# A change to a kernel

A Trainium2 kernel in raw Bass for eight cores. Each change is traced through the code before it is run; then its result is given, and at the end why.

## The inputs

From the reference program:

~~~python
kernel_name = 'mk_seq_postln_d1_jaxref_2048_4ccf0b'
~~~

The reference program's inputs, by name, type and shape, before any split over the cores:

~~~text
L0_attn_hidden_states: float32 [1, 8192, 2048]
L0_attn_wq: float32 [2048, 2048]
L0_attn_bq: float32 [2048]
L0_attn_wk: float32 [2048, 2048]
L0_attn_bk: float32 [2048]
L0_attn_wv: float32 [2048, 2048]
L0_attn_bv: float32 [2048]
L0_attn_wo: float32 [2048, 2048]
L0_attn_bo: float32 [2048]
L0_ffn_w_up: float32 [4096, 2048]
L0_ffn_w_down: float32 [2048, 4096]
~~~

## The kernel

This version passes the check below. Parts that the changes do not touch are left out, as marked.

~~~python
import math
import contextlib
import numpy as np
import concourse.bass as bass
import concourse.mybir as mybir
from concourse.ap import AP
from concourse.bass_utils import run_bass_kernel_spmd
F32 = mybir.dt.float32
BF16 = mybir.dt.bfloat16
F16 = mybir.dt.float16
F8 = mybir.dt.float8e4
AX = mybir.AluOpType
ACT = mybir.ActivationFunctionType
AXL = mybir.AxisListType
S, D, DF = 8192, 2048, 4096
NH, NCORES = 16, 8
T, NT = 1024, 8
NQ = 104
NWIN, QW, KW = 13, 8, 80
GW = NWIN * 128
NCH, NFCH = 16, 32
# ... lines 22 to 26 left out
RND = 12582912.0
# ... lines 28 to 30 left out
NXR = 64
XRW = 1792
NREST = 4 * XRW
OWN0 = 7 * 128
NPAIR = 64
class Sig:
    def __init__(self, sem, name, marks):
        self.sem, self.name, self.n = sem, name, 0
        self.marks, self.seen = marks, {}
    def up(self, inst, key=None, by=1):
        inst.then_inc(self.sem, by)
        self.n += by
        if key is not None:
            self.seen[key] = self.n
        return inst
    def dma(self, inst, key=None):
        return self.up(inst, key, 16)
# ... lines 48 to 64 left out
def _stage(inputs):
# ... lines 66 to 94 left out
    for c in range(NCORES):
# ... lines 96 to 105 left out
        for h in range(NH):
            for i in range(QW):
                for j in range(10 * i, 10 * i + 10):
                    mask[h * QW + i, 0, j] = ISQD
                    slot = (NWIN - 1) * QW + i
                    if slot < nq and q0 + (NWIN - 1) * KW + j < S:
# ... lines 112 to 115 left out
        m["xt_own"] = np.ascontiguousarray(
            own.reshape(NT, 128, NCH, 128).transpose(0, 3, 2, 1)
            .reshape(NT, 128, D))
        m["xr"] = np.ascontiguousarray(
            xr.reshape(4, XRW, NCH, 128).transpose(2, 0, 3, 1)
            .reshape(NXR, 128, XRW))
# ... lines 122 to 137 left out
def build_program(marks):
# ... lines 139 to 144 left out
    xto_d = din("xt_own", [NT, 128, D])
    xr_d = din("xr", [NXR, 128, XRW])
# ... lines 147 to 153 left out
    wup_d = din("wup", [NFCH, 128, D])
    wdn_d = din("wdn", [NFCH, 128, D])
# ... lines 156 to 158 left out
    bo_d = din("bo", [1, D])
# ... lines 160 to 166 left out
    with contextlib.ExitStack() as stk:
        ent = stk.enter_context
        def sig(name):
            s = Sig(ent(nc.semaphore(name)), name, marks)
            sigs.append(s)
            return s
        mem = ent(nc.sbuf_tensor("mem", [128, 53184], F32))
        pb = [ent(nc.psum_tensor(f"pb{i}", [128, 512], F32)) for i in range(8)]
        def at(off, cols, dt=F32):
            n = cols * {F32: 4, BF16: 2, F16: 2, F8: 1}[dt] // 4
            v = mem.ap()[:, off // 4: off // 4 + n]
            return v if dt == F32 else v.bitcast(dt)
        R1, R2, R3, R4, R5, R6 = (106496, 131072, 159744, 186368, 193024,
                                  199680)
        gsb = at(0, NCH * GW)
        wsl = [at(R1 + 8192 * i, D) for i in range(3)]
        raw = [at(R2 + 8192 * i, D) for i in range(3)]
        xpart = at(R6 + 5952, NXR)
        wpart = at(R6 + 6208, NWIN * NCH)
        xqt = at(R3, NCH * NQ)
        qsb = at(R3 + 6656, D)
        bqb = at(R3 + 14848, D)
        gsl = [at(8192 * i, D) for i in range(13)]
        rsl = [at(R3 + 8192 * i, D) for i in range(3)]
        xwt = [at(155648 + 5120 * i, NCH * KW) for i in range(6)] + \
            [at(R1 + 16384, NCH * KW)]
# ... lines 193 to 199 stand in the diff
        abc = at(R5, GW)
        mask = at(R6, 2 * (KW + 1))
        sm = at(R6 + 704, NWIN * (KW + 1))
        diag = at(R4, GW)
        onesb = at(R6 + 4928, 128, BF16)
        hh4 = at(R6 + 5952, 2048, BF16)
        ident = at(R6 + 10048, 128)
        ones = at(R6 + 10560, 128)
        ident16 = at(R6 + 11072, 128, F16)
        bkt = at(R6 + 11328, NH)
        bvt = at(R6 + 11392, NH)
        stats = at(R6 + 11456, 400)
# ... lines 212 to 217 left out
        smax, ssum, sem_, sdinv, sa = (stat(NWIN) for _ in range(5))
        csv = stat(NH)
        xs1, xs2 = stat(NH), stat(NH)
        wtot, wscale, winv, wtmp = (stat(2) for _ in range(4))
        zsq, zvar, zsd, zr, zu, zmx, hk = (stat(NT) for _ in range(7))
        tmp = stat(16)
        ytmp = stat(16)
        ysa, yqa, ysb, yqb = (stat(NT) for _ in range(4))
        o2s = stat(NT)
        negr = stat(1)
        xh = [at((0 if t < 4 else 65536) + t % 4 * 8192, D, BF16)
              for t in range(NT)]
# ... lines 230 to 236 stand in the diff
        q16 = at(114688, D, F16)
        cb = at(118784, 1024)
        sqd = at(186368, D, BF16)
        bh = at(122880, D, BF16)
        bl = at(126976, D, BF16)
        fmh = at(176128, D, BF16)
        fml = at(180224, D, BF16)
        udump = at(190464, D, BF16)
        ddump = at(40960, D, BF16)
        hq = [at(8192 * t, DF, BF16) for t in range(NT)]
        G = [at(65536 + 16384 * i, DF) for i in range(4)]
        upr = [at(155648 + 4096 * i, 2 * D, F8) for i in range(3)]
# ... lines 249 to 251 left out
        rp = [at(184320 + 2048 * i, 512) for i in range(2)]
        HL = 5
        hh = [at(188416 + 2048 * i, 512, BF16) for i in range(HL)]
        hl = [at(188416 + 2048 * i + 1024, 512, BF16) for i in range(HL)]
        dn = [at(65536 + 16384 * i, 8 * D, F8) for i in range(2)]
        yo = [184320, 192512, 155648, 98304, 106496, 114688, 122880, 163840]
        y = [at(o, D) for o in yo]
        mb = at(172032, D)
        ydump = at(180224, D, BF16)
        d_c, d_q, d_bo, d_hh = sig("d_c"), sig("d_q"), sig("d_bo"), sig("d_hh")
        d_bq = sig("d_bq")
        d_wg = [sig(f"d_wg{i}") for i in range(13)]
# ... lines 264 to 276 stand in the diff
        v_y, a_y, p_y = sig("v_y"), sig("a_y"), sig("p_y")
        def bcast_rows(src, n):
            return AP(src.tensor, src.offset, [[0, n], [1, D]])
        slot_sets = {
            "q": [(gsl[i], d_wg[i]) for i in range(13)],
            "k": [(wsl[i], d_ww[i]) for i in range(3)] +
                 [(rsl[i], d_wr[i]) for i in range(3)],
            "v": [(rsl[1], d_wr[1]), (rsl[2], d_wr[2]), (wsl[2], d_ww[2]),
                  (rsl[0], d_wr[0]), (wsl[1], d_ww[1]), (wsl[0], d_ww[0])],
            "o": [(gsl[i], d_wg[i]) for i in range(4, 8)] +
                 [(wsl[i], d_ww[i]) for i in (1, 0, 2)],
        }
# ... lines 289 to 300 left out
        for t in range(2, NT):
            ring("f", t, 4)
            ring("q", t - 2, 2)
        ring("q", NT - 2, 2)
        ring("q", NT - 1, 2)
# ... lines 306 to 323 left out
            if q < 1 or q > 3:
                return []
            a, b = 2 * (q - 1), 2 * (q - 1) + 1
            out = [(a, k) for k in range(9) if k // 2 == s - 2]
            out += [(b, k) for k in range(9) if k == s - 6]
            return out
        def flips_at(m):
            q, s = m // 16, m % 16
            if 1 <= q <= 3 and s in (7, 8):
                return [(2 * (q - 1), 2 * (s - 7) + k) for k in range(2)]
            if 1 <= q <= 3 and s == 15:
                return [(2 * (q - 1) + 1, k) for k in range(2)]
# ... lines 336 to 368 stand in the diff
            [(2, t) for t in range(8)] + [(3, t) for t in range(8)]
        def sync_prog(sp):
            def weight(i):
                src = (wq_d, wk_d, wv_d, wo_d)[i // 16]
                dst, sem = wslot(i)
                sem.dma(sp.dma_start(
                    out=dst[:, :],
                    in_=src[i % 16 * 128:i % 16 * 128 + 128, :]), i)
            d_q.dma(sp.dma_start(out=xqt[:, :], in_=xq_d), "all")
            for i in range(4):
                weight(i)
            d_c.dma(sp.dma_start(out=ident[:, :], in_=ident_d), "id")
            d_c.dma(sp.dma_start(out=bkt[:, :], in_=bk_d))
            d_c.dma(sp.dma_start(out=bvt[:, :], in_=bv_d))
            d_c.dma(sp.dma_start(out=mask[:, :], in_=mask_d), "all")
            for i in range(4, 10):
                weight(i)
            d_bq.dma(sp.dma_start(out=bqb[0:1, :], in_=bq_d), "all")
            for i in range(10, 13):
                weight(i)
            for i in range(13, 16):
                sp.wait_ge(p_at.sem, p_at["w", i - 13])
# ... lines 391 to 393 left out
            sp.wait_ge(p_at.sem, p_at["qt", 3])
            for i in range(19, 22):
                weight(i)
            for i in range(22, 32):
                sp.wait_ge(p_at.sem, p_at["w", i - 6])
                weight(i)
            def keys(w):
                if w >= 7:
                    sp.wait_ge(p_at.sem, p_at["xt", w - 7, 3])
                    sp.wait_ge(v_x.sem, v_x["wr", w - 7])
                else:
                    sp.wait_ge(p_at.sem,
                               p_at["w", (26, 27, 27, 30, 31, 31, 31)[w]])
                k = xtslot(w)
                d_xt[k].dma(sp.dma_start(out=xwt[k][:, :], in_=xwt_d[w]), w)
            for w in range(NWIN):
                keys(w)
            for i, w in ((32, 7), (33, 9), (34, 10), (35, 12)):
                sp.wait_ge(p_at.sem, p_at["xt", w, 3])
                sp.wait_ge(v_x.sem, v_x["wr", w])
                weight(i)
            for i, w in ((36, 11), (37, 12)):
                sp.wait_ge(p_at.sem, p_at["g", w, 3])
                weight(i)
# ... lines 418 to 428 stand in the diff
            sp.wait_ge(v_at.sem, v_at["band"])
            d_bp.dma(sp.dma_start(out=band_park, in_=band[0:NQ, :]), "all")
            for m in range(16):
                sp.wait_ge(a_w.sem, a_w["sgn", 0, 2 * m + 1])
                d_pk[m % 3].dma(sp.dma_start(out=wup_park[m],
                                             in_=uprb[m % 3][:, :]), m)
            for m in range(16, NPAIR):
                sp.wait_ge(p_f.sem, p_f["up", m - 3])
                if m < 19:
                    sp.wait_ge(d_pk[(m - 3) % 3].sem, d_pk[(m - 3) % 3][m - 3])
                sp.wait_ge(d_pk[m % 16 % 3].sem, d_pk[m % 16 % 3][m % 16])
                d_up[m % 3].dma(sp.dma_start(out=uprb[m % 3][:, :],
                                             in_=wup_park[m % 16]), m)
            def own(t):
                d_yi[t].dma(sp.dma_start(
                    out=y[t][:, :], in_=x_own[t * 128:(t + 1) * 128, :]), t)
            sp.wait_ge(p_f.sem, p_f["up", NPAIR - 1])
# ... lines 446 to 457 left out
            sp.wait_ge(d_bp.sem, d_bp["all"])
            d_m.dma(sp.dma_start(out=mb[:, :],
                                 in_=bcast_rows(band_park[NQ - 1:NQ, :], 128)),
                    "all")
            sp.wait_ge(v_y.sem, v_y["m", 6])
            d_m7.dma(sp.dma_start(out=mb[0:NQ, :], in_=band_park))
            d_m7.dma(sp.dma_start(
                out=mb[NQ:128, :],
                in_=bcast_rows(band_park[NQ - 1:NQ, :], 128 - NQ)), "all")
            for t in range(NT):
                sp.wait_ge(v_y.sem, v_y["y", t])
                d_yo.dma(sp.dma_start(out=y_out[t * 128:(t + 1) * 128, :],
                                      in_=y[t][:, :]), t)
            sp.wait_ge(d_yo.sem, d_yo[NT - 1])
        def gpsimd_prog(gp):
            last = {}
            for s in range(NLOAD):
                k = place(s)
                if k in last:
                    sg, key = raw_free(last[k])
# ... lines 478 to 502 stand in the diff
            seen_by = {}
            def claim(b):
                if b in seen_by:
                    s, key = seen_by[b]
                    te.wait_ge(s.sem, s[key])
            te.wait_ge(d_q.sem, d_q["all"])
            for cc in range(NCH):
                wt, sem = wslot(cc)
                te.wait_ge(sem.sem, sem[cc])
                for ns in range(4):
                    mm = te.matmul(
                        pb[ns][0:NQ, :], xqt[:, cc * NQ:(cc + 1) * NQ],
                        wt[:, ns * 512:(ns + 1) * 512],
                        start=(cc == 0), stop=False)
                if cc == NCH - 1:
                    te.wait_ge(v_at.sem, v_at["consts"])
                    te.wait_ge(d_bq.sem, d_bq["all"])
# ... lines 520 to 525 left out
            te.wait_ge(d_c.sem, d_c["all"])
# ... lines 527 to 671 left out
            te.wait_ge(d_bo.sem, d_bo["all"])
            for ns in range(4):
                claim(4 + ns)
                te.matmul(pb[4 + ns][0:NQ, :], ones[0:1, 0:NQ],
                          bob[0:1, ns * 512:(ns + 1) * 512],
# ... lines 677 to 691 left out
            p = p_z
# ... lines 693 to 707 left out
            def meanrow():
                te.wait_ge(a_z.sem, a_z["bf"])
                te.wait_ge(v_z.sem, v_z["bf"])
                for g in range(4):
                    b = bank("m", 0, g)
                    for j in range(4):
                        for ts in range(2):
                            c0 = (4 * g + j) * 128 + NQ
                            mm = te.matmul(
                                pb[b][0:128 - NQ, :],
                                (bh if ts == 0 else bl)[:, c0:c0 + 128 - NQ],
# ... lines 719 to 722 left out
            def hadx(t, g):
                b = bank("f", t, g)
                if g == 0:
                    te.wait_ge(v_z.sem, v_z["xl", t])
                for j in range(4):
                    c0 = (4 * g + j) * 128
                    for src in (xh[t], xl[t]) + ((bh, bl) if t == 7 else ()):
                        mm = te.matmul(
                            pb[b][:, :], src[:, c0:c0 + 128],
                            hh4[:, j * 512:(j + 1) * 512],
                            start=(j == 0 and src is xh[t]),
                            stop=(t == 7 and j == 3 and src is bl))
# ... lines 735 to 766 left out
            te.wait_ge(d_hh.sem, d_hh["all"])
# ... lines 768 to 771 left out
            for t in range(NT):
# ... lines 773 to 776 left out
            flipq(NT - 2)
            wsum(0, 0)
            flipq(NT - 1)
            p = p_f
            def up_proj(m):
# ... lines 782 to 785 left out
                if m < 16:
                    te.wait_ge(a_w.sem, a_w["sgn", 0, 2 * m + 1])
                else:
                    te.wait_ge(d_up[m % 3].sem, d_up[m % 3][m])
                for c in range(2):
                    for cc in range(NCH):
                        c0 = c * D + cc * 128
                        mm = te.matmul(
                            pb[b][:, c * 256:(c + 1) * 256],
                            upr[m % 3][:, c0:c0 + 128],
# ... lines 796 to 799 left out
            def had2(t, g):
# ... lines 801 to 804 left out
                for j in range(4):
                    n, c0 = n0 + j // 2, j % 2 * 256 + t % 2 * 128
                    for ts in range(2):
                        src = (hh if ts == 0 else hl)[n % HL]
                        mm = te.matmul(
                            pb[b][:, :], src[:, c0:c0 + 128],
# ... lines 811 to 835 left out
            for n, (q, t) in enumerate(downs):
# ... lines 837 to 846 left out
                for fc in range(NFCH):
                    if fc % 4 == 0 and t == 0:
                        i = 8 * q + fc // 4
                        te.wait_ge(a_w.sem, a_w["sgn", 1, i])
                    c0 = fc * 512
                    mm = te.matmul(
                        pb[b][:, :], hq[t][:, fc * 128:(fc + 1) * 128],
                        dn[q % 2][:, c0:c0 + 512],
                        start=(fc == 0), stop=(fc == NFCH - 1))
                p_y.up(mm, ("dn", q, t))
                seen_by[b] = (v_y, ("e", q, t))
        def vector_prog(ve):
            v_at.up(ve.memset(ones[:, :], 1.0))
            v_at.up(ve.memset(sm[:, :], 0.0))
            v_at.up(ve.memset(onesb[0:1, :], 1.0))
# ... lines 862 to 871 stand in the diff
                ve.wait_ge(d_xt[k].sem, d_xt[k][w])
                v_x.up(ve.tensor_reduce(
                    wpart[:, w * NCH:(w + 1) * NCH],
                    apx(xwt[k], 0, [[KW, NCH], [1, KW]]), AXL.X,
                    AX.add), ("wr", w))
            add_tiles(0, 17)
            v = v_at
            ve.wait_ge(p_at.sem, p_at["w", 15])
            for ns in range(2):
                c = slice(ns * 512, (ns + 1) * 512)
                v.up(ve.tensor_copy(qsb[0:NQ, c], pb[ns][0:NQ, :]), ("q", ns))
            ve.wait_ge(d_c.sem, d_c["all"])
            v.up(ve.tensor_copy(ident16[:, :], ident[:, :]))
            for k in range(4):
                ve.wait_ge(p_at.sem, p_at["qt", k])
                v.up(ve.tensor_copy(qtt[:, k * 4 * NQ:(k + 1) * 4 * NQ],
                                    pb[4 + k][:, 0:4 * NQ]), ("qt", k))
            for k in range(4):
                ve.wait_ge(p_at.sem, p_at["beta", k])
# ... lines 891 to 895 left out
            def softmax(bi, tiles):
                w0, nb = SBATCH[bi]
                n1 = KW + 1
                full = apx(sm, w0 * n1, [[n1, nb], [1, n1]])
                body = apx(sm, w0 * n1, [[n1, nb], [1, KW]])
                em = apx(sm, w0 * n1 + KW, [[n1, nb]])
                cut = [s[:, w0:w0 + nb] for s in (smax, ssum, sem_, sdinv, sa)]
                ve.wait_ge(v.sem, v.n)
                ve.wait_ge(p_at.sem, p_at["s", w0 + nb - 1])
                n0 = nb - (1 if bi == NB - 1 else 0)
                v.up(ve.tensor_tensor(
                    apx(sm, w0 * n1, [[n1, n0], [1, KW]]),
                    apx(pb[bi % 2].ap(), 0, [[KW, n0], [1, KW]]),
                    apx(mask, 0, [[0, n0], [1, KW]]), AX.mult),
                    ("s", bi) if bi < NB - 1 else None)
                if bi == NB - 1:
                    v.up(ve.tensor_tensor(
                        sm[:, (NWIN - 1) * n1:(NWIN - 1) * n1 + KW],
                        pb[bi % 2][:, (nb - 1) * KW:nb * KW],
                        mask[:, n1:n1 + KW], AX.mult), ("s", bi))
                ve.wait_ge(v.sem, v.n)
                v.up(ve.tensor_reduce(cut[0], full, AXL.X, AX.max))
                ve.wait_ge(v.sem, v.n)
                v.up(ve.tensor_tensor(full, full, apx(smax, w0, [[1, nb], [0, n1]]),
                                      AX.subtract),
                     ("d", bi))
                add_tiles(*tiles)
                ve.wait_ge(a_at.sem, a_at["e", bi])
                v.up(ve.tensor_reduce(cut[1], full, AXL.X, AX.add))
                v.up(ve.tensor_copy(cut[2], em))
                ve.wait_ge(v.sem, v.n)
                v.up(ve.scalar_tensor_tensor(cut[1], cut[2], float(S - n1),
                                             cut[1], AX.mult, AX.add))
                ve.wait_ge(v.sem, v.n)
                v.up(ve.reciprocal(cut[3], cut[1]))
                v.up(ve.tensor_tensor(
                    body, body, apx(sem_, w0, [[1, nb], [0, KW]]),
                    AX.subtract))
                ve.wait_ge(v.sem, v.n)
                v.up(ve.tensor_tensor(cut[4], cut[2], cut[3], AX.mult))
                v.up(ve.tensor_tensor(
# ... lines 937 to 968 stand in the diff
                ve.wait_ge(v.sem, v.n)
                v.up(ve.tensor_tensor(xs1[:, c], xs1[:, c], xs2[:, c],
                                      AX.add))
                ve.wait_ge(v.sem, v.n)
                v.up(ve.tensor_scalar(
                    apx(gsb, 4 * g * GW + (NWIN - 1) * 128 + QW - 1,
                        [[GW, 4], [QW, NH]]),
                    apx(xs1, 4 * g, [[1, 4], [0, NH]]), 1.0 / S, None,
                    AX.mult), ("cs", g))
            ve.wait_ge(v_x.sem, v_x["wr", NWIN - 1])
            v.up(ve.tensor_reduce(
                xs2[:, :], apx(wpart, 0, [[1, NCH], [NCH, NWIN]]), AXL.X,
                AX.add))
            ve.wait_ge(a_at.sem, a_at["g", NWIN - 1, 3])
            colsum(0)
            v.up(ve.tensor_tensor(
                apx(diag, 0, [[128, NWIN], [1, 128]]),
                apx(ident, 0, [[0, NWIN], [1, 128]]),
# ... lines 987 to 993 stand in the diff
                           0.0))
            ve.wait_ge(p_at.sem, p_at["w", 47])
            for b in range(4):
                v.up(ve.tensor_copy(csv[:, 4 * b:4 * b + 4],
                                    apx(pb[b].ap(), NQ - 1, [[NQ, 4]])))
            ve.wait_ge(v.sem, v.n)
            for h in range(NH):
                v.up(ve.scalar_tensor_tensor(
                    apx(ctxt, h * NQ, [[QW, NWIN], [1, QW]]),
                    apx(abc, h * QW, [[128, NWIN], [1, QW]]),
                    csv[:, h:h + 1],
                    apx(pb[h // 4].ap(), h % 4 * NQ, [[QW, NWIN], [1, QW]]),
                    AX.mult, AX.add), ("cx", h) if h < NH - 1 else "cx")
            def low(t):
# ... lines 1008 to 1016 stand in the diff
                c = slice(ns * 512, (ns + 1) * 512)
                v.up(ve.tensor_copy(band[0:NQ, c], pb[4 + ns][0:NQ, :]),
                     "band")
            def recip(v, dst, src, scr):
                ve.wait_ge(v.sem, v.n)
                v.up(ve.reciprocal(dst, src))
                ve.wait_ge(v.sem, v.n)
                v.up(ve.tensor_tensor(scr, src, dst, AX.mult))
                ve.wait_ge(v.sem, v.n)
                v.up(ve.tensor_scalar(scr, scr, -1.0, 2.0, AX.mult, AX.add))
                ve.wait_ge(v.sem, v.n)
                v.up(ve.tensor_tensor(dst, dst, scr, AX.mult))
                ve.wait_ge(v.sem, v.n)
            def wsum(m):
                ve.wait_ge(a_w.sem, a_w["abs", m, 31])
                v_w.up(ve.tensor_reduce(wtot[:, m:m + 1],
                                        wabs[:, 32 * m:32 * m + 32],
                                        AXL.X, AX.add), ("sum", m))
            def wscl(m, b):
                c = slice(m, m + 1)
                ve.wait_ge(p_w.sem, p_w[m])
                v_w.up(ve.tensor_scalar(wscale[:, c], pb[b][:, 0:1], WMEAN,
                                        EPS, AX.mult, AX.max), ("tot", m))
                recip(v_w, winv[:, c], wscale[:, c], wtmp[:, c])
            def wround(m, j):
                s = sgn_slot(m, j)
                k = place(s)
                ve.wait_ge(d_r[k].sem, d_r[k][s])
# ... lines 1045 to 1051 stand in the diff
                c0 = 4 * k * 128
                ve.wait_ge(a_z.sem, a_z["bh", k])
                v.up(ve.scalar_tensor_tensor(
                    apx(bl, c0, [[128, 4], [1, NQ]]),
                    apx(pb[zb["b", 0, k]].ap(), 0, [[NQ, 4], [1, NQ]]), 1.0,
                    apx(bh, c0, [[128, 4], [1, NQ]]),
                    AX.bypass, AX.subtract), ("bl", k))
            ve.wait_ge(v.sem, v.n)
            v.up(ve.tensor_copy(apx(bl, NQ, [[128, NCH], [1, 128 - NQ]]),
                                apx(bl, NQ - 1, [[128, NCH], [0, 128 - NQ]])),
                 "bf")
            for g in range(4):
                c = slice(g * 512, (g + 1) * 512)
                ve.wait_ge(a_z.sem, a_z["mh", g])
# ... lines 1066 to 1073 stand in the diff
                if g == 1:
                    ve.wait_ge(v.sem, v.n)
                one = cb[:, g // 2 * 512:g // 2 * 512 + 512]
                two = pb[zb["f", t, g]][:, :]
                o = (g - 1) * 512
                v.up(ve.tensor_tensor(fc_[:, o:o + 512], one, two, AX.add))
                v.up(ve.tensor_tensor(fc_[:, o + 512:o + 1024], one, two,
                                      AX.subtract), ("bf", t, g))
            def bsum(t):
                ve.wait_ge(v.sem, v.n)
                v.up(ve.tensor_tensor(fb[:, 0:1024], fc_[:, 0:1024],
                                      fc_[:, 1024:2048], AX.add))
                v.up(ve.tensor_tensor(fb[:, 1024:2048], fc_[:, 0:1024],
# ... lines 1087 to 1089 left out
            def peak(t):
                c = slice(t, t + 1)
                ve.wait_ge(v.sem, v.n)
                v.up(ve.tensor_reduce(zmx[:, c], fb[:, :], AXL.X, AX.max,
# ... lines 1094 to 1097 left out
            def quant(t):
# ... lines 1099 to 1108 left out
                if t >= 1:
                    ve.wait_ge(p_z.sem, p_z["xq", t - 1, 1])
# ... lines 1111 to 1115 left out
            for t in range(NT):
                peak(t)
                if t < NT - 1:
# ... lines 1119 to 1126 left out
                if t < NT - 1:
# ... lines 1128 to 1179 left out
            def piece(t, k):
# ... lines 1181 to 1190 left out
                elif k == 1:
                    v_f.up(ve.tensor_tensor(odd, even, odd, AX.subtract))
                elif k == 2:
# ... lines 1194 to 1197 left out
                elif k == 3:
# ... lines 1199 to 1202 left out
                elif k == 4:
                    v_f.up(ve.tensor_reduce(tmp[:, 8:9], TT[:, :], AXL.X,
                                            AX.max, apply_absolute_value=True))
                elif k == 5:
                    v_f.up(ve.tensor_reduce(tmp[:, 9:11], even, AXL.X, AX.max,
                                            apply_absolute_value=True))
                elif k == 6:
                    v_f.up(ve.tensor_reduce(tmp[:, 11:12], tmp[:, 8:11],
                                            AXL.X, AX.max))
                    ve.wait_ge(v_f.sem, v_f.n)
                    v_f.up(ve.tensor_scalar(tmp[:, 12:13], tmp[:, 11:12],
                                            hk[:, c], EPS, AX.mult, AX.max))
                    recip(v_f, tmp[:, 13:14], tmp[:, 12:13], tmp[:, 14:15])
                    v_f.up(ve.tensor_scalar(tmp[:, 15:16], tmp[:, 13:14],
                                            hk[:, c], 127.0, AX.mult,
                                            AX.mult))
                    v_f.up(ve.tensor_scalar(o2s[:, c], tmp[:, 12:13],
# ... lines 1220 to 1225 stand in the diff
                        apx(hq16, 0, [[2048, 2], [1, 1024]]), even,
                        tmp[:, 15:16], RND16, AX.mult, AX.add), ("fin", t))
                else:
                    v_f.up(ve.tensor_scalar(
                        apx(hq16, 1024, [[2048, 2], [1, 1024]]), tt,
                        tmp[:, 15:16], RND16, AX.mult, AX.add), ("q", t))
            v = v_z
            for m in range(NSTEP):
                if m < 14:
                    wround(0, 2 * m + 4)
                    wround(0, 2 * m + 5)
                if m >= 1 and blocks_at(m - 1) and blocks_at(m - 1)[1] >= 4:
# ... lines 1238 to 1304 left out
            for t in range(NT):
# ... lines 1306 to 1310 left out
                if t < 7:
                    ve.wait_ge(d_m.sem, d_m["all"])
# ... lines 1313 to 1315 left out
            ve.wait_ge(d_m7.sem, d_m7["all"])
# ... lines 1317 to 1346 left out
            for t in range(NT):
                if t + 1 < NT:
                    evict(25 + t)
                norm(t)
        def scalar_prog(se):
            a = a_at
            se.wait_ge(p_at.sem, p_at["w", 15])
            for ns in range(2, 4):
                c = slice(ns * 512, (ns + 1) * 512)
                a.up(se.activation(qsb[0:NQ, c], pb[ns][0:NQ, :], ACT.Copy),
                     ("q", ns))
            for h in range(NH):
                for k in range(4):
                    b = (4 + h * 4 + k) % 8
                    se.wait_ge(p_at.sem, p_at["gq", h, k] if k < 3
                               else p_at["w", 16 + h])
                    a.up(se.activation(
# ... lines 1364 to 1366 left out
                        ACT.Copy), ("gq", h, k))
# ... lines 1368 to 1372 left out
            def probs(bi):
# ... lines 1374 to 1376 left out
                se.wait_ge(p_at.sem, p_at["ET", bi])
                a.up(se.activation(ets[0:KW, w0 * 128:(w0 + nb) * 128],
                                   pb[2 + bi % 2][0:KW, 0:nb * 128],
                                   ACT.Copy), ("ET", bi))
            def turn(w):
                for k in range(4):
                    se.wait_ge(p_at.sem, p_at["xt", w, k])
                    a.up(se.activation(
                        xws[w % 2][0:KW, k * 512:(k + 1) * 512],
                        pb[4 + k][0:KW, :], ACT.Copy), ("xt", w, k))
            def mix(w):
                for k in range(4):
                    se.wait_ge(p_at.sem, p_at["g", w, k])
                    a.up(se.activation(
# ... lines 1391 to 1398 stand in the diff
                probs(bi)
                for w in range(w0, w0 + nb):
                    if 2 <= w + 1 < NWIN:
                        turn(w + 1)
# ... lines 1403 to 1408 stand in the diff
                n = 512 if i < 3 else 128
                se.wait_ge(p_at.sem, p_at["a", i])
                a.up(se.activation(abc[:, i * 512:i * 512 + n],
                                   pb[4 + i][:, 0:n], ACT.Copy,
                                   scale=float(S)), ("a", i))
            def wabsum(m, k):
                s = abs_slot(m, k)
# ... lines 1416 to 1428 stand in the diff
                k = place(sgn_slot(m, j))
                se.wait_ge(v_w.sem, v_w["rnd", m, j])
                if m == 0:
                    c0, dst = j % 2 * D, upr[j // 2 % 3]
                    if j // 2 >= 3 and j % 2 == 0:
                        o = j // 2 - 3
                        se.wait_ge(d_pk[o % 3].sem, d_pk[o % 3][o])
                        se.wait_ge(p_f.sem, p_f["up", o])
                else:
# ... lines 1438 to 1444 stand in the diff
            wabsum(0, 0)
            wabsum(0, 1)
            for h in range(NH):
                se.wait_ge(v_at.sem, v_at["cx", h] if h < NH - 1
                           else v_at["cx"])
# ... lines 1450 to 1467 stand in the diff
                    apx(bh, 4 * k * 128, [[128, 4], [1, NQ]]),
                    apx(pb[zb["b", 0, k]].ap(), 0, [[NQ, 4], [1, NQ]]),
                    ACT.Copy), ("bh", k))
            se.wait_ge(a.sem, a.n)
# ... lines 1472 to 1486 stand in the diff
                    se.wait_ge(v_z.sem, v_z["bf", t - 1, 3])
                a.up(se.activation(cb[:, g * 256:g * 256 + 512],
                                   pb[zb["f", t, g]][:, :], ACT.Copy),
                     ("f", t, g))
            def square(t):
                se.wait_ge(v_z.sem, v_z["fb", t])
                if t >= 1:
                    se.wait_ge(a.sem, a.seen["sq", t - 1])
                a.up(se.activation(sqd[:, :], fb[:, :], ACT.Square,
                                   accum_out=zsq[:, t:t + 1]), ("sq", t))
            def root(t):
                se.wait_ge(v_z.sem, v_z["var", t])
                a.up(se.activation(zsd[:, t:t + 1], zvar[:, t:t + 1],
                                   ACT.Sqrt), ("sd", t))
            def ints(t):
                for k in range(2):
                    se.wait_ge(p_z.sem, p_z["xq", t, k])
                    a.up(se.activation(
                        apx(xq[t // 2], 8 * k * 256 + t % 2 * 128,
                            [[256, 8], [1, 128]]),
                        apx(pb[zb["q", t, k]].ap().bitcast(F16), 0,
                            [[128, 8], [1, 128]]),
                        ACT.Copy, bias=-RND16), ("xq", t, k))
            block(0, 0)
# ... lines 1511 to 1524 stand in the diff
            ints(NT - 1)
            wsign(0, 2)
            wsign(0, 3)
            def relu(m):
                se.wait_ge(p_f.sem, p_f["up", m])
                if m >= 2:
                    se.wait_ge(v_f.sem, v_f["lo", m - 2])
                    se.wait_ge(a_f.sem, a_f.seen["sq", m - 2])
                a_f.up(se.activation(rp[m % 2][:, :], pb[m % 3][:, :],
                                     ACT.Relu), ("r", m))
                se.wait_ge(a_f.sem, a_f.n)
                a_f.up(se.activation(rp[m % 2][:, :], rp[m % 2][:, :],
                                     ACT.Square), ("sq", m))
            def keep(t, g):
# ... lines 1539 to 1541 left out
                a_f.up(se.activation(G[t % 4][:, g * 512:(g + 1) * 512],
                                     pb[hb[t, g]][:, :], ACT.Copy),
                       ("g", t, g))
            def ints2(t, k, b):
                se.wait_ge(p_f.sem, p_f["t", t, k])
                a_f.up(se.activation(hq[t][:, k * 1024:(k + 1) * 1024],
                                     pb[b].ap().bitcast(F16), ACT.Copy,
                                     bias=-RND16), ("hqk", t, k))
            for m in range(NSTEP):
# ... lines 1551 to 1559 left out
                if 16 <= m < 48:
                    wabsum(1, m - 16)
# ... lines 1562 to 1572 left out
            def sums(t, lo, hi, s, qq, key):
                se.wait_ge(a.sem, a.n)
                a.up(se.activation(ydump[:, lo:hi], y[t][:, lo:hi],
                                   ACT.Identity, accum_out=s[:, t:t + 1]))
                se.wait_ge(a.sem, a.n)
                a.up(se.activation(ydump[:, lo:hi], y[t][:, lo:hi],
                                   ACT.Square, accum_out=qq[:, t:t + 1]),
                     (key, t))
            for t in range(NT):
# ... lines 1582 to 1586 left out
            for t in range(NT):
# ... lines 1588 to 1609 left out
~~~

## The check

Each version is built for the chip and then run in the instruction-level simulator with its race detector on. The run must end, and the outputs must be finite and agree with the reference within bounds. A version can fail by a data race, a semaphore race, a deadlock, NaN or inf, wrong values, a read of memory that it has not written, or a refusal by the build. The simulator fills memory that was never written with NaN and refuses most reads of bytes that still belong to an earlier tile.

## Change 1, to the kernel above

~~~diff
--- before.py
+++ after.py
@@ -193,7 +193,7 @@
         xws = wsl[0:2]
         ctxt = at(R3, NCH * NQ)
         band = at(R3 + 6656, D)
-        bob = at(R3 + 14848, D)
+        bob = at(24576, D)
         qtt = at(R4, NH * NQ)
         ets = at(R4, GW)
         beta = at(R5, GW)
@@ -230,7 +230,8 @@
         xl = [at((0 if t < 4 else 65536) + t % 4 * 8192 + 4096, D, BF16)
               for t in range(NT)]
         early = [at(8192 * i, D) for i in range(4)]
-        ring7 = early + [raw[1], raw[2], raw[0]]
+        slots = early + [raw[1], raw[2], raw[0]] + \
+            [at(49152, D), at(57344, D), at(167936, D)]
         xq = [at(32768 + 8192 * q, NCH * 256, BF16) for q in range(4)]
         fb = at(98304, D)
         fc_ = at(106496, D)
@@ -264,13 +265,14 @@
         d_ww = [sig(f"d_ww{i}") for i in range(3)]
         d_wr = [sig(f"d_wr{i}") for i in range(3)]
         d_xt = [sig(f"d_xt{i}") for i in range(7)]
-        d_r = [sig(f"d_r{i}") for i in range(7)]
+        d_r = [sig(f"d_r{i}") for i in range(10)]
         d_bp = sig("d_bp")
         d_pk = [sig(f"d_pk{i}") for i in range(3)]
         d_up = [sig(f"d_up{i}") for i in range(3)]
         d_yi = [sig(f"d_yi{i}") for i in range(NT)]
         d_m, d_m7, d_yo = sig("d_m"), sig("d_m7"), sig("d_yo")
         v_x, v_at, a_at, p_at = sig("v_x"), sig("v_at"), sig("a_at"), sig("p_at")
+        a_x = sig("a_x")
         v_w, a_w, p_w = sig("v_w"), sig("a_w"), sig("p_w")
         v_z, a_z, p_z = sig("v_z"), sig("a_z"), sig("p_z")
         v_f, a_f, p_f = sig("v_f"), sig("a_f"), sig("p_f")
@@ -336,33 +338,41 @@
             if 2 <= q <= 4 and s == 0:
                 return [(2 * (q - 2) + 1, 2 + k) for k in range(2)]
             return []
-        NLOAD, KEEP0, KEEP1, PRE = 190, 7, 3, 4
+        KEEP0, KEEP1, PRE = 8, 3, 2
+        UP0 = 72 + 32 - KEEP0
+        SUM1 = UP0 + 32
+        DN0 = SUM1 + 32 - KEEP1
+        NLOAD = DN0 + 32
+        ON_ACT = (31, 33, 34, 39, 42, 45, 48, 51, 54, 56, 58, 60, 62)
         def raw_free(s):
             if s < 64:
-                return v_x, ("x", s)
+                return a_x if s in ON_ACT else v_x, ("x", s)
             if s < 64 + PRE:
                 return a_w, ("abs", 0, s - 64)
             if s < 72 + PRE:
                 return v_z, ("xl", s - 64 - PRE)
-            if s < 97:
+            if s < UP0:
                 return a_w, ("abs", 0, s - 72)
-            if s < 129:
-                return a_w, ("sgn", 0, s - 97)
-            if s < 158:
-                return a_w, ("abs", 1, s - 129)
-            return a_w, ("sgn", 1, s - 158)
+            if s < SUM1:
+                return a_w, ("sgn", 0, s - UP0)
+            if s < DN0:
+                return a_w, ("abs", 1, s - SUM1)
+            return a_w, ("sgn", 1, s - DN0)
         def abs_slot(m, k):
             if m == 0:
                 return 64 + k if k < PRE else 72 + k
-            return 129 + k
+            return SUM1 + k
         def sgn_slot(m, c):
-            return (97 if m == 0 else 158) + c
+            return (UP0 if m == 0 else DN0) + c
         def place(s):
-            if s < 97:
+            if s < 72 + PRE:
                 return 4 + (s - 1) % 3
-            if s < 129:
-                return (s - 97) % 7
-            return 4 + (s - 129) % 3
+            if s < UP0:
+                return (5, 6, 4, 7, 8, 5, 6, 4, 9, 7, 8, 5, 6, 4, 9, 7, 8,
+                        5, 6, 4, 9, 5)[s - 72 - PRE]
+            if s < SUM1:
+                return (0, 1, 2, 3, 6, 4, 9, 5)[(s - UP0) % 8]
+            return 4 + (s - SUM1) % 3
         downs = [(0, t) for t in range(3)] + [(1, t) for t in range(3)] + \
             [(0, 3), (0, 4), (1, 3), (1, 4)] + \
             [(0, t) for t in range(5, 8)] + [(1, t) for t in range(5, 8)] + \
@@ -418,11 +428,11 @@
             for i in range(38, 48):
                 sp.wait_ge(p_at.sem, p_at["w", i - 6])
                 weight(i)
+                if i == 42:
+                    d_bo.dma(sp.dma_start(out=bob[0:1, :], in_=bo_d), "all")
             for i in range(48, 54):
                 sp.wait_ge(p_at.sem, p_at["w", i - 10])
                 weight(i)
-            sp.wait_ge(p_at.sem, p_at["w", 45])
-            d_bo.dma(sp.dma_start(out=bob[0:1, :], in_=bo_d), "all")
             for i in range(54, 64):
                 sp.wait_ge(p_at.sem, p_at["w", i - 7])
                 weight(i)
@@ -478,25 +488,29 @@
                     gp.wait_ge(sg.sem, sg[key])
                 elif k < 4:
                     gp.wait_ge(p_z.sem, p_z["f", k, 3])
+                elif 7 <= k < 9:
+                    gp.wait_ge(p_at.sem, p_at["w", 50 + k])
+                elif k == 9:
+                    gp.wait_ge(d_bp.sem, d_bp["all"])
                 if s == 64 + PRE:
                     gp.wait_ge(v_at.sem, v_at["cs", 3])
                     d_hh.dma(gp.dma_start(out=hh4[:, :], in_=hh4_d), "all")
                 last[k] = s
-                dst = ring7[k][:, :]
+                dst = slots[k][:, :]
                 if s < 64:
-                    dst, src = ring7[k][:, 0:XRW], xr_d[s]
+                    dst, src = slots[k][:, 0:XRW], xr_d[s]
                 elif s < 64 + PRE:
                     src = wup_d[(s - 64 + KEEP0) % 32]
                 elif s < 72 + PRE:
                     src = xto_d[s - 64 - PRE]
-                elif s < 104:
+                elif s < UP0 + KEEP0:
                     src = wup_d[(s - 72 + KEEP0) % 32]
-                elif s < 129:
-                    src = wup_d[s - 97]
-                elif s < 161:
-                    src = wdn_d[(s - 129 + KEEP1) % 32]
+                elif s < SUM1:
+                    src = wup_d[s - UP0]
+                elif s < DN0 + KEEP1:
+                    src = wdn_d[(s - SUM1 + KEEP1) % 32]
                 else:
-                    src = wdn_d[s - 158]
+                    src = wdn_d[s - DN0]
                 d_r[k].dma(gp.dma_start(out=dst, in_=src), s)
         def tensor_prog(te):
             p = p_at
@@ -862,10 +876,12 @@
             v_at.up(ve.memset(negr[:, :], -RND), "consts")
             def add_tiles(lo, hi):
                 for j in range(lo, hi):
+                    if j in ON_ACT:
+                        continue
                     k = place(j)
                     ve.wait_ge(d_r[k].sem, d_r[k][j])
                     v_x.up(ve.tensor_reduce(
-                        xpart[:, j:j + 1], ring7[k][:, 0:XRW], AXL.X,
+                        xpart[:, j:j + 1], slots[k][:, 0:XRW], AXL.X,
                         AX.add), ("x", j))
             def add_window(w):
                 k = xtslot(w)
@@ -937,32 +953,34 @@
                     body, body, apx(sdinv, w0, [[1, nb], [0, KW]]),
                     AX.mult), ("E", bi))
             add_tiles(17, 29)
+            for w in range(3):
+                add_window(w)
+            add_tiles(29, 31)
             ve.wait_ge(p_at.sem, p_at["w", 31])
             v.up(ve.memset(ets[64:128, :], 0.0), "ets")
-            for w in range(3):
-                add_window(w)
-                add_tiles(29 + w, 30 + w)
             softmax(0, (32, 33))
             for w in range(3, 6):
                 add_window(w)
-                add_tiles(30 + w, min(35, 31 + w))
-            softmax(1, (35, 36))
-            add_tiles(36, 40)
+            add_tiles(35, 36)
+            softmax(1, (36, 37))
+            add_tiles(37, 44)
             for w in range(6, 9):
                 add_window(w)
-            softmax(2, (40, 41))
-            add_tiles(41, 46)
+            softmax(2, (44, 45))
+            add_tiles(46, 53)
             for w in range(9, 11):
                 add_window(w)
-            softmax(3, (46, 47))
-            add_tiles(47, 52)
+            softmax(3, (53, 54))
+            add_tiles(55, 58)
             for w in range(11, NWIN):
                 add_window(w)
-            softmax(4, (52, 53))
-            add_tiles(53, 59)
+            softmax(4, (59, 60))
+            add_tiles(61, NXR)
             def colsum(g):
                 c = slice(4 * g, 4 * g + 4)
-                ve.wait_ge(v_x.sem, v_x["x", 16 * g + 15])
+                ve.wait_ge(v_x.sem, v_x["x", (15, 30, 47, 63)[g]])
+                if g >= 1:
+                    ve.wait_ge(a_x.sem, a_x["x", (31, 45, 62)[g - 1]])
                 v.up(ve.tensor_reduce(
                     xs1[:, c], apx(xpart, 16 * g, [[4, 4], [1, 4]]), AXL.X,
                     AX.add))
@@ -987,7 +1005,6 @@
                 apx(sa, 0, [[1, NWIN], [0, 128]]), AX.mult), "dg")
             colsum(1)
             colsum(2)
-            add_tiles(59, NXR)
             colsum(3)
             ve.wait_ge(a_at.sem, a_at["a", 3])
             v.up(ve.memset(apx(abc, (NWIN - 1) * 128 + QW - 1, [[QW, NH]]),
@@ -1008,9 +1025,9 @@
                 k = place(64 + PRE + t)
                 ve.wait_ge(a_z.sem, a_z["xh", t])
                 v_z.up(ve.scalar_tensor_tensor(
-                    xl[t][:, :], ring7[k][:, :], 1.0, xh[t][:, :],
+                    xl[t][:, :], slots[k][:, :], 1.0, xh[t][:, :],
                     AX.bypass, AX.subtract), ("xl", t))
-            for t in range(6):
+            for t in range(NT):
                 low(t)
             ve.wait_ge(p_at.sem, p_at["w", 63])
             for ns in range(4):
@@ -1045,7 +1062,7 @@
                 if m == 0 and j < KEEP0:
                     ve.wait_ge(a_w.sem, a_w["abs", 0, 32 - KEEP0 + j])
                 v_w.up(ve.tensor_scalar(
-                    ring7[k][:, :], ring7[k][:, :], winv[:, m:m + 1], RND,
+                    slots[k][:, :], slots[k][:, :], winv[:, m:m + 1], RND,
                     AX.mult, AX.add), ("rnd", m, j))
             v = v_z
             for k in range(4):
@@ -1066,8 +1083,6 @@
                 v.up(ve.scalar_tensor_tensor(
                     fml[0:1, c], pb[zb["m", 0, g]][0:1, :], 1.0,
                     fmh[0:1, c], AX.bypass, AX.subtract), ("ml", g))
-            for t in range(6, NT):
-                low(t)
             def bfly(t, g):
                 ve.wait_ge(a_z.sem, a_z["f", t, g - 1])
                 ve.wait_ge(p_z.sem, p_z["f", t, g])
@@ -1220,6 +1235,8 @@
                                             zsd[:, c], 1.0 / 127.0, AX.mult,
                                             AX.mult))
                 elif k == 7:
+                    if t == 0:
+                        ve.wait_ge(a_w.sem, a_w["sgn", 0, 31])
                     if t >= 1:
                         ve.wait_ge(p_f.sem, p_f["t", t - 1, 3])
                     v_f.up(ve.tensor_scalar(
@@ -1391,8 +1408,17 @@
                         apx(gsb, 4 * k * GW + w * 128, [[GW, 4], [1, 128]]),
                         apx(pb[4 + k].ap(), 0, [[128, 4], [1, 128]]),
                         ACT.Copy), ("g", w, k))
+            def xsum(j):
+                k = place(j)
+                se.wait_ge(d_r[k].sem, d_r[k][j])
+                a_x.up(se.activation(
+                    slots[k][:, 0:XRW], slots[k][:, 0:XRW], ACT.Identity,
+                    accum_out=xpart[:, j:j + 1]), ("x", j))
             turn(0)
+            xsum(31)
             turn(1)
+            xsum(33)
+            xsum(34)
             exps(0)
             for bi in range(NB):
                 w0, nb = SBATCH[bi]
@@ -1403,6 +1429,8 @@
                     mix(w)
                     if w == 0:
                         exps(1)
+                    if w < 10:
+                        xsum(ON_ACT[3 + w])
                 if bi + 2 < NB:
                     exps(bi + 2)
             for i in range(4):
@@ -1416,13 +1444,13 @@
                 slot = place(s)
                 kept = 32 - (KEEP0, KEEP1)[m]
                 se.wait_ge(d_r[slot].sem, d_r[slot][s])
-                out = ring7[slot] if k < kept else (udump, ddump)[m]
+                out = slots[slot] if k < kept else (udump, ddump)[m]
                 if m == 1 and k == kept:
                     se.wait_ge(p_f.sem, p_f["up", 31])
                 if k > kept:
                     se.wait_ge(a_w.sem, a_w.n)
                 a_w.up(se.activation(
-                    out[:, :], ring7[slot][:, :], ACT.Abs,
+                    out[:, :], slots[slot][:, :], ACT.Abs,
                     accum_out=wabs[:, 32 * m + k:32 * m + k + 1]),
                     ("abs", m, k))
             def wsign(m, j):
@@ -1438,7 +1466,7 @@
                     c0, dst = j % 8 * D, dn[j // 8 % 2]
                     if j % 8 == 0 and j >= 16:
                         se.wait_ge(p_y.sem, p_y["dn", j // 8 - 2, 7])
-                a_w.up(se.activation(dst[:, c0:c0 + D], ring7[k][:, :],
+                a_w.up(se.activation(dst[:, c0:c0 + D], slots[k][:, :],
                                      ACT.Sign, bias=negr[:, :],
                                      saturate=False),
                        ("sgn", m, j))
@@ -1450,18 +1478,18 @@
                 c = slice(h * NQ, (h + 1) * NQ)
                 a.up(se.activation(ctxt[:, c], ctxt[:, c], ACT.Identity,
                                    bias=bvt[:, h:h + 1]), ("cx", h))
-            wabsum(0, 2)
-            wabsum(0, 3)
             a = a_z
             def high(t):
                 k = place(64 + PRE + t)
                 se.wait_ge(d_r[k].sem, d_r[k][64 + PRE + t])
-                if t == 0:
-                    se.wait_ge(p_at.sem, p_at["w", 47])
-                a.up(se.activation(xh[t][:, :], ring7[k][:, :], ACT.Copy),
+                if t in (0, 3):
+                    se.wait_ge(p_at.sem, p_at["w", 47 if t == 0 else 48])
+                a.up(se.activation(xh[t][:, :], slots[k][:, :], ACT.Copy),
                      ("xh", t))
-            for t in range(6):
+            for t in range(NT):
                 high(t)
+            for k in range(2, 5):
+                wabsum(0, k)
             for k in range(4):
                 se.wait_ge(p_z.sem, p_z["b", k])
                 a.up(se.activation(
@@ -1472,15 +1500,14 @@
             a.up(se.activation(apx(bh, NQ, [[128, NCH], [1, 128 - NQ]]),
                                apx(bh, NQ - 1, [[128, NCH], [0, 128 - NQ]]),
                                ACT.Copy), "bf")
-            high(6)
+            wabsum(0, 5)
             for g in range(4):
                 c = slice(g * 512, (g + 1) * 512)
                 se.wait_ge(p_z.sem, p_z["m", g])
                 a.up(se.activation(fmh[0:1, c], pb[zb["m", 0, g]][0:1, :],
                                    ACT.Copy), ("mh", g))
-            high(7)
-            wabsum(0, 4)
-            wabsum(0, 5)
+            wabsum(0, 6)
+            wabsum(0, 7)
             def block(t, g):
                 se.wait_ge(p_z.sem, p_z["f", t, g])
                 if t >= 1 and g == 0:
@@ -1511,14 +1538,15 @@
             block(0, 2)
             for t in range(NT):
                 square(t)
+                wabsum(0, 8 + 3 * t)
                 if t < NT - 1:
                     block(t + 1, 0)
                     block(t + 1, 2)
                 root(t)
                 if t >= 1:
                     ints(t - 1)
-                for k in range(6 + 4 * t, min(32, 10 + 4 * t)):
-                    wabsum(0, k)
+                wabsum(0, 9 + 3 * t)
+                wabsum(0, 10 + 3 * t)
             se.wait_ge(d_bp.sem, d_bp["all"])
             wsign(0, 0)
             wsign(0, 1)
~~~

### Trace

1. Hunks in order.
   - `bob` moves to byte 24576.
   - `slots` grows to ten: 49152, 57344 and 167936 are added, with ten `d_r` semaphores and a new `a_x`.
   - The load tables change (`KEEP0` 8, `PRE` 2, `UP0` 96, `SUM1` 128, `DN0` 157, `NLOAD` 189), as do `place` and `raw_free`.
   - The bias load moves to just after weight 42.
   - gpsimd gets first-use waits for slots 7, 8 and 9.
   - Vector skips the `ON_ACT` tiles and reorders the rest. `colsum` waits on two engines. All `low(t)` move ahead of the band copy.
   - `piece(0,7)` gains a wait on `sgn 0,31`.
   - Scalar gains `xsum`, and its `high` and `wabsum` calls are reordered.

2. Load tables. `abs_slot(0,2)` is 74, with source `wup_d[10]`. `abs_slot(0,24)` is 96 = `UP0`, with source (96-72+8)%32 = 0, which is what `sgn_slot(0,0)` needs. s=103 gives 7, and s=104 gives `wup_d[8]`. s=157 gives `wdn_d[0]`, s=160 gives `wdn_d[3]`, and the last, s=188, gives 31. The literal tuple covers s=74..95, 22 values, and it has 22 entries. The indices agree.

3. Does the early bias load hit live `gsb`? Chunk cc starts at 6656·cc bytes. Bytes 24576..32768 lie in chunks 3 and 4 (chunk 4 ends at 33280). Just before it, weight 42 executes `sp.wait_ge(p_at.sem, p_at["w", i - 6])`, which is w36, the V weight of chunk 4. The o-slot waits fit the same chunk order: weight 48 at 32768..40960 touches chunks up to 6 and waits w38. The exact V matmul lines are left out, but the printed waits agree with this reading.

4. `bob` against `xh[3]` (24576..28672) and `xl[3]`. `high(3)` waits w48. The bias matmul targets the banks of the output projection, and TensorE matmuls complete in program order. `xl[3]` follows `xh[3]` through `a_z`. The exact place of the w48 increment is left out.

5. Can the split sums deadlock? Load s (3 ≤ s < 64) waits for tile s-3.
   - First: `xsum(31)` needs load 31, freed by vector tile 28, which precedes softmax 0. `xsum(33)` needs tile 30, also earlier. Load 34 needs `a_x` 31, which Scalar has already issued.
   - Middle: `xsum(39)` needs vector tile 36, which is inside softmax 1 after its subtract and before its wait on `e,1`. Scalar issues `exps(1)` first. Vector tile 43 needs load 42 issued, hence `a_x` 39, after mix 0.
   - Late: vector tile 52 needs `a_x` 48 (w=3), and tile 57 needs `a_x` 54 (w=5). `xsum(62)` needs tile 59, which is after softmax 4's subtract, and tile 63 needs `a_x` 60.
   - `SBATCH` is left out. With batches of about three windows every edge points backwards.

6. `colsum` group 1 covers 16..31: vector's last is 30 and Scalar's is 31. Group 2's are 47 and 45, and group 3's are 63 and 62. The waits name exactly these. The `hh4` DMA overwrites `xpart` at s=66 after `cs,3`, which follows all these reads. `xsum` writes its slot in place, and the reload waits for `a_x`. An Identity activation in fp32 with an accumulator output is legal on ScalarE.

7. Slots 7 and 8. Bytes 49152 and 57344 are `gsl[6]` and `gsl[7]`. The seven-slot o ring uses them for weights 50 and 57, and for 51 and 58. The new wait `p_at["w", 50 + k]` gives 57 and 58. Later `xq[2]` and `xq[3]` take those bytes. The last loads there are s=89 and s=90, abs k=17 and 18, run at t=3 of the square loop. `ints(4)` comes at t=5. Before it, `wabsum(0,23)` waits for load 95, which waited for abs 19. That chain orders them.

8. Slot 9 is bytes 167936..176128. Its late conflict appears to be `hq16`, whose address is left out. `piece(0,7)` waits for `sgn 0,31`; `wround(0,31)` is issued at m=13, well before pieces exist. No cycle is visible.

9. Slot 9's early conflict is `band = at(R3 + 6656, D)`, bytes 166400..174592. The overlap is 167936..174592, band columns 384..2047. Who reads `band`? One reader is the park DMA, `d_bp`. The other is TensorE: Scalar and Vector form `bh` and `bl` from `pb[zb["b", 0, k]]` in a [128, NQ] layout after `p_z["b", k]`, and the printed code makes no other copy of band. So the PE must read `band` to produce those banks. Its lines are left out, but the data has no other printed source.

10. Is the slot 9 load ordered after that PE read? The tuple puts 9 at index 8, so the first use is s=82. `last` has no entry for 9, so the only wait is `gp.wait_ge(d_bp.sem, d_bp["all"])`. That DMA waits for `v_at["band"]`, which is the same event that releases the PE. It proves that the copy was written and parked, and says nothing of the PE's read of `band`.

11. Do earlier gpsimd waits close it? s=74, 75 and 76 wait `xl` 5, 6 and 7, all before the band copy on Vector. s=77 and 78 wait w57 and w58, before band exists. s=79, 80 and 81 reuse the slots of 74, 75 and 76 and wait abs 2, 3 and 4. Scalar issues `for k in range(2, 5): wabsum(0, k)` before its first `se.wait_ge(p_z.sem, p_z["b", k])`. The first gpsimd waits on `p_z` are for slots 0..3, at s=96 and later. No chain from the PE's band reads reaches load 82.

12. Does the old code protect this range? The old ring had no slot there, so the wait is new and is all the protection there is. The DMA may overwrite band columns while the PE reads them. By timing the PE may finish during the park DMA, whose fixed cost is about 2 µs per the Trainium skill's DMA page. That is elapsed time and gives no semaphore edge.

13. Weighing: tables, ring dependencies, bias placement and slots 7 and 8 hold on the printed lines. The slot 9 load against the PE's read of `band` is a write after read with no ordering. The race detector should report it before any value error shows. The forecast is a data race on bytes 167936..174592. The remaining doubt is that the PE lines are left out.

Verdict before the run: it fails with a data race (chance of passing: 24 in 100).

### Result

The version failed with a data race.

~~~text
RaceCondition: Single-core race (core 0)
WRITE(mem) without proper synchronization with prior op READ(mem) which is PE instruction #1370, but this WRITE is only synchronized with PE instructions through #1334. The current op is SDMA packets on SWDGE queue 0 (qPoolDynamic) engines 0,1,2,3,4,5,6,7,8,9,10,11,12,13,14,15 (#83 on engine 0).
Prior Instruction I-2500 :  PE Matmult out=[dt.float32@pb4_set+312:[[512, 128], [1, 104]]] in=[dt.float32@mem_set+52432:[[53184, 104], [1, 104]], dt.float32@mem_set+41984:[[53184, 104], [1, 128]]] start_tensor_calc=True stop_tensor_calc=True is_transpose=True tile_size=(128, 128) tile_position=(0, 0)  update:S[p_z]++1
Current Instruction I-581 :  PL DMACopy out=[dt.float32@mem_set+41984:[[53184, 128], [1, 2048]]] in=[dt.float32@wup_set+4718592:[[2048, 128], [1, 2048]]] queue=qPoolDynamic mode=Copy oob_is_err=True cce_op=AluOpType.bypass single_packet=False ant_dge_precooked=False  update:S[d_r9]+=16
~~~

## Trying a fix

Steps 9 to 11 found this fault. The WRITE, `d_r9` at element 41984 (byte 167936), is slot 9's first load, of `wup_d[18]`. The READ, PE #1370, is the transpose of `band` column 384 into `pb4` column 312; the load is ordered only through PE #1334. A repair needs `p_z["b", 3]`, because later groups likely read to column 2047; `d_bp` must stay.

~~~diff
--- before.py
+++ after.py
@@ -493,4 +493,5 @@
                 elif k == 9:
                     gp.wait_ge(d_bp.sem, d_bp["all"])
+                    gp.wait_ge(p_z.sem, p_z["b", 3])
                 if s == 64 + PRE:
                     gp.wait_ge(v_at.sem, v_at["cs", 3])
~~~

The count `p_z["b", 3]` comes after all four transpose groups, since TensorE matmuls complete in program order, so load 82 follows every read of `band`. The new risk is a cycle. Scalar needs only loads up to 76 before its `bh` copies, and Vector's `low(7)` needs load 73, so none shows. What remains is a later race on slot 9 against the left-out address of `hq16`, or another hidden by the first, which leaves moderate doubt. Chance of passing: 82 in 100.

The patched version passed the check.

The pass confirms that the wait on `p_z["b", 3]` orders load 82 after the PE's reads of `band`; the patched version was not run on a chip. The patch cures the fault. Load 82 and the Pool loads queued behind it give up the overlap with those reads. That groups 1 to 3 read up to column 2047 rests on left-out lines. Waiting in `gpsimd_prog` on `a_z["bh", 3]` would likely serve too.

## Why change 1 failed

The rule, from the message and the code, is that a write must be ordered, directly or through a chain, after every earlier reader of its bytes, not just one. Before the change the ring had no slot over `band`, so no load needed this edge. A chip has no other edge here either, so weights could replace `band` under the PE; the park DMA, whose fixed cost alone is roughly 2 µs, may often hide it (not run).

The trace in hindsight. The forecast was right. Steps 9 to 11 decided it and hold.

Step 9 inferred the PE read from left-out lines, and the message confirms it. Step 10's statement that the same event releases the PE also rests on unseen lines, though the race does not need it.

Steps 3 and 4 (early bias load, place of the w48 increment), step 5 (`SBATCH` left out) and step 8 (`hq16` address) stayed partly open. The patched version passes with those lines unchanged, which settles them for the simulator. The trace named no second fault, and none showed.

To carry over. When a load ring gains a slot over a buffer still in use, list every reader of those bytes on every engine and DMA queue, and check that the first load is ordered after each. Completion of a DMA copying the buffer out says nothing of a PE read of the same bytes that its issuing engine had not waited for, directly or through a chain, before issuing it.
